# A change to a kernel

A Trainium2 kernel in raw Bass. Each change is traced through the code before it is run; then its result is given, and at the end why.

## The inputs

The reference program's inputs, by name, type and shape:

~~~text
L0_attn_a_x: float32 [8, 256, 128]
L0_attn_a_w_qkv: float32 [3072, 128]
L0_attn_a_w_out: float32 [128, 1024]
L0_attn_a_rel_bias: float32 [255, 16]
L0_attn_b_w_kv_down: float32 [128, 128]
L0_attn_b_w_kv_up: float32 [128, 2048]
L0_attn_b_w_q: float32 [128, 1024]
L0_attn_b_w_out: float32 [1024, 128]
L0_ffn_Wr: float32 [128, 8]
L0_ffn_br: float32 [8]
L0_ffn_ln_g: float32 [128]
L0_ffn_ln_b: float32 [128]
L0_ffn_W1: float32 [8, 128, 512]
L0_ffn_b1: float32 [8, 512]
L0_ffn_W2: float32 [8, 512, 128]
L0_ffn_b2: float32 [8, 128]
~~~

## The kernel

This version passes the check below. Parts that the changes do not touch are left out, as marked.

~~~python
from contextlib import ExitStack
import numpy as np
import concourse.bass as bass
from concourse import mybir
F32 = mybir.dt.float32
F32R = mybir.dt.float32r
I32 = mybir.dt.int32
U32 = mybir.dt.uint32
ALU = mybir.AluOpType
ACT = mybir.ActivationFunctionType
AX = mybir.AxisListType.X
NT = 16
NB = 8
NE = 8
NU = 8 * NB
CH = ((0, 12), (12, 16))
REGS = tuple(128 * (b - a) + 128 for a, b in CH)
XROWS = tuple(NE * r + 7 * 128 for r in REGS)
NS = tuple(b - a + 7 for a, b in CH)
F_OF = (0, NS[0])
# ... lines 21 to 26 stand in the diff
NOWHERE = 1 << 20
# ... lines 28 to 35 stand in the diff
    VALUES |= {8 * _b + 2 * _n - 2: (_b, _n) for _n in range(4)}
VALUE_NO = {v: i for i, v in enumerate(VALUES[s] for s in sorted(VALUES))}
NY = 8
NX = 24
BLOCKS = [[(k, min(16, r // 128 - k)) for k in range(0, r // 128, 16)] for r in XROWS]
# ... lines 41 to 55 stand in the diff
    return b if c == 0 and 0 <= b < NB else None
def pre_at(s, part, st):
    if s == PRE_0[part]:
        return 0 if st else None
    b = at(s, PRE[part])
    return b if b else None
def post_at(s, part):
    if s == LAST_POST[part]:
        return NB - 1
    b = at(s, POST[part])
    return b if b is not None and b < NB - 1 else None
def nrm1_by_dve(u):
    return u > NU - 4
def build(nc, t):
    pe, dve, act, pool, sp = nc.tensor, nc.vector, nc.scalar, nc.gpsimd, nc.sync
# ... lines 71 to 80 left out
    xs_dram = [[nc.dram_tensor(f"xs_scratch{st}{c}", (XROWS[c], 129), F32).ap() for c in range(2)] for st in range(2)]
    ys_dram = [nc.dram_tensor(f"ys_scratch{st}", (NT * 128, 128), F32).ap() for st in range(2)]
    x = sb("x", [128, NT, 128])
    w1 = sb("w1", [128, NE, WE])
    w2 = sb("w2", [128, NE * 4, 128])
# ... lines 86 to 88 left out
    posf = sb("posf", [128, 4])
    run = sb("run", [128, NE])
    bas, hot = sb("bas", [128, 4, NE]), sb("hot", [128, 4, NE])
    gmx, cnt = sb("gmx", [128, 4]), sb("cnt", [128, 64])
# ... lines 93 to 100 left out
    brb = sb("brb", [128, NE])
    wr = sb("wr", [128, NE])
# ... lines 103 to 107 left out
    lg = sb("lg", [128, NT, NE])
    iota_i = sb("iota_i", [128, 32], I32)
    iota_e = sb("iota_e", [128, NE])
# ... lines 111 to 120 left out
    f_xs = sb("f_xs", [128, NX, 129])
    f_ys = sb("f_ys", [128, NY, 128])
    f_xt = [sb(f"f_xt{i}", [128, 512]) for i in range(2)]
    f_e = [sb(f"f_e{i}", [128, NE]) for i in range(6)]
    f_g, f_g2 = sb("f_g", [128, NS[0], NE]), sb("f_g2", [128, NS[0], NE])
    f_k16 = sb("f_k16", [128, NE, 12])
    f_row, f_ri = sb("f_row", [128, NF]), sb("f_ri", [128, NF], I32)
    f_ei = sb("f_ei", [128, NF], I32)
    f_sub = sb("f_sub", [128, 12, NE])
# ... lines 130 to 169 left out
    d_xs = [sem(f"d_xs{g}") for g in range(NG)]
# ... lines 171 to 180 left out
    a_o, a_oTs, a_pTs, a_cnt, a_kd = (sem(n) for n in ("a_o", "a_oTs", "a_pTs", "a_cnt", "a_kd"))
    a_fx, a_fr, a_ge = (sem(n) for n in ("a_fx", "a_fr", "a_ge"))
    v_c = sem("v_c")
# ... lines 184 to 186 left out
    v_var0, v_var1, v_xh, v_res, v_ph, v_xn = (
        sem(n) for n in ("v_var0", "v_var1", "v_xh", "v_res", "v_ph", "v_xn"))
    v_lg, v_hot, v_used, v_pos = (sem(n) for n in ("v_lg", "v_hot", "v_used", "v_pos"))
    v_rowi, v_ei, v_gs, v_end = (sem(n) for n in ("v_rowi", "v_ei", "v_gs", "v_end"))
    v_fw, v_fy = sem("v_fw"), sem("v_fy")
    xv = t["x"].rearrange("b (s p) d -> p (b s) d", p=128)
# ... lines 193 to 198 stand in the diff
        ins.then_inc(p_set, 1)
        set_n[0] += 1
        pool.wait_ge(p_set, set_n[0])
        return set_n[0]
    setup(pool.memset(ident[:, :], 0.0))
    k_id = setup(pool.affine_select(out=ident[:, :], in_=ident[:, :], compare_op=ALU.not_equal, fill=1.0,
# ... lines 205 to 212 left out
    def pool_steps(st):
        U0, B0 = NU * st, NB * st
        to_send = []
        def send():
            j, r, b = to_send.pop(0)
            c = b >= NB - 2
            pool.wait_ge(d_empty[st][c], FILLS[c])
            pool.wait_ge(v_pos, NR * st + r + 1)
            pool.wait_ge(p_xn, B0 + b + 1)
            pool.indirect_dma_start(
                xs_dram[st][c], bass.IndirectOffsetOnAxis(ap=posi[:, j:j + 1].bitcast(U32), axis=0), xn[:, j, :], None
            ).then_inc(d_row[c], 16)
        def weigh(u):
# ... lines 226 to 228 left out
            for hh in range(1 if nrm1_by_dve(u) else 2):
                for it in range(2):
                    w = 128 if st and it == 0 else 256
                    q = slice(2 * hh + it, 2 * hh + it + 1)
                    i = pool.tensor_scalar(ring[:, hh, it, 0:w], ring[:, hh, it, 0:w], rs[:, q], 1.0,
                                           ALU.mult, ALU.mult)
            i.then_inc(p_nrm, 1)
        def back(n):
            pool.wait_ge(v_fy, NF * st + n + 1)
            pool.indirect_dma_start(
                ys_dram[st], bass.IndirectOffsetOnAxis(ap=f_xs[:, n % NX, 128:129].bitcast(U32), axis=0),
                f_ys[:, n % NY, :], None, bounds_check=NT * 128 - 1, oob_is_err=False).then_inc(d_ys[n % NY], 16)
        def step(s):
            n = s - F0
            if 3 <= s < NU + 3:
                weigh(s - 3)
            if (b := pre_at(s - 1, "a", st)) is not None:
                pool_pow(rstd, half[:, 0:2], v_var0, p_pow0, B0 + b + 1)
            if (b := at(s, 13)) is not None and b < NB - 1:
                pool_pow(r2, half[:, 0:4], v_var1, p_pow1, B0 + b + 1)
            if s == LAST_POST["sums"]:
                pool_pow(r2, half[:, 0:4], v_var1, p_pow1, B0 + NB)
            if (b := post_at(s, "a")) is not None:
                pool.wait_ge(v_xn, B0 + b + 1)
                if B0 + b == 0:
                    pool.wait_ge(d_ln, 48)
                xx = xn[:, 2 * b:2 * b + 2, 0:128]
                pool.tensor_tensor(xx, xx, bc2(lng), ALU.mult).then_inc(p_set, 1)
                set_n[0] += 1
                pool.wait_ge(p_set, set_n[0])
                pool.tensor_tensor(xx, xx, bc2(lnb), ALU.add).then_inc(p_xn, 1)
# ... lines 260 to 271 stand in the diff
        setup(pool.iota(iota_i[:, :], pattern=[[1, 32]], base=0, channel_multiplier=0))
        setup(pool.tensor_copy(iota_s[:, :], iota_i[:, 0:NS[0]]))
        setup(pool.tensor_scalar(iota_k[:, :], iota_i[:, 0:16], 128.0, 0.0, ALU.mult, ALU.add))
        k["iota"] = setup(pool.tensor_scalar(iota_e[:, :], iota_i[:, 0:NE], -1.0, float(NE), ALU.mult, ALU.add))
        setup(pool.memset(ones[:, :], 1.0))
        k["tri"] = setup(pool.affine_select(out=tri[:, :], in_=ones[:, :], compare_op=ALU.is_gt, fill=0.0,
# ... lines 278 to 285 left out
    def pool_program():
# ... lines 287 to 289 left out
        for s in range(OFF + STEPS):
            if s < STEPS:
                steps[0](s)
            if s >= OFF + min(PRE_0.values()):
# ... lines 294 to 300 left out
    def spare(use, done, n, bank=None):
        if bank is None:
            bank = turn.pop(0)
            turn.append(bank)
        bank_of[use] = bank
        return claim(bank, done, n)
# ... lines 307 to 317 left out
    def h_bank(n):
        return ps[1 + n % 2] if n < 20 else ps[4 + n % 2]
    def y_bank(n):
        if n < 3:
            return ps[5]
        if n % 2 == 0 or n == NF - 1:
# ... lines 324 to 329 stand in the diff
        def pre_b(b):
            PX = spare(("x", B0 + b), v_x, B0 + b + 1, None if B0 + b else 7)
            pe.wait_ge(v_xh, B0 + b + 1)
            for j in range(2):
                i = tr(PX[:, 128 * j:128 * j + 128], a_xh[:, j, :])
            i.then_inc(t_x, 1)
        def pre_c(b):
            PX = spare(("l", b), v_l, b + 1)
            pe.wait_ge(a_x, B0 + b + 1)
            pe.wait_ge(v_x, B0 + b + 1)
            if b == 0:
                pe.wait_ge(a_kd, 1)
                pe.wait_ge(v_kd, 1)
            three(PX[:, 0:256], kdh[:, :], kdl[:, :], a_xth[b % 2][:, :], a_xtl[b % 2][:, :]).then_inc(t_lat, 1)
# ... lines 344 to 350 left out
        def values(b, n):
            k = 4 * B0 + VALUE_NO[(b, n)] + 1
            j, half_ = n // 2, n % 2
            PX = spare(("v", st, b, n), a_vs, k)
# ... lines 355 to 360 left out
            three(PX[:, :], kH[b % 2][:, c], kL[b % 2][:, c], wvh[:, r], wvl[:, r]).then_inc(t_v, 1)
        def QK(u):
# ... lines 363 to 373 left out
            if U0 and u == 0:
                pe.wait_ge(v_wv, 3)
                pe.wait_ge(v_wo, 3)
                pe.wait_ge(v_res, NB)
# ... lines 378 to 381 left out
        def S(u):
            qk = a_qk[(U0 + u) % 2]
            pe.wait_ge(a_t, U0 + u + 1)
            for hh, bank in enumerate(((1, 2), (3, 7))[u % 2]):
                claim(bank, v_mn, 2 * (U0 + u) + hh + 1)
            for it in range(2):
                w = 128 if causal and it == 0 else 256
                for hh in range(2):
                    rows = slice(64 * hh, 64 * hh + 64)
                    i = pe.matmul(PS[u % 2][hh][:, 256 * it:256 * it + w], qk[rows, 128 * it:128 * it + 128],
                                  qk[rows, 256:256 + w], start=True, stop=True)
            i.then_inc(t_s, 1)
        def TR(u):
            ring = a_ring[(U0 + u) % 4]
            pe.wait_ge(p_nrm, U0 + u + 1)
            if nrm1_by_dve(u):
                pe.wait_ge(v_nrm, 3 * st + u - (NU - 4))
            for hh in range(2):
# ... lines 400 to 402 left out
                for jt in range(2):
                    for it in range(2):
                        if causal and jt > it:
                            continue
                        i = tr(bank[:, 256 * jt + 128 * it:256 * jt + 128 * it + 128],
                               ring[:, hh, it, 128 * jt:128 * jt + 128])
# ... lines 409 to 431 left out
        def out(b):
            PX = spare(("o", B0 + b), a_oTs, 7 * st + b + 1)
# ... lines 434 to 436 left out
            for c in range(8):
                i = three(PX[:, 0:256], wo[:, c, 0:128], wo[:, c, 128:256], a_oh[:, c, :], a_ol[:, c, :],
                          first=(c == 0), last=(c == 7))
            i.then_inc(t_out, 1)
        def out_2(b):
            PX = spare(("o2", B0 + b), v_res, NB * st + b + 1)
            pe.wait_ge(a_oTs, 7 * st + b + 1)
            for j in range(2):
                i = tr(PX[:, 128 * j:128 * j + 128], a_oT[:, 128 * j:128 * j + 128])
            i.then_inc(t_o2, 1)
        def out_last(*cs):
            b = NB - 1
            if cs[0] == 0:
                spare(("o", B0 + b), v_res, B0 + NB, 7)
            for c in cs:
                pe.wait_ge(a_o, (U0 + 8 * b + c + 2) // 2)
                pe.wait_ge(v_o, (U0 + 8 * b + c + 2) // 2)
                for j, bank in enumerate((ps[7], PT_)):
                    r = slice(128 * j, 128 * j + 128)
                    pe.matmul(bank[:, 0:256], a_oh[:, c, r], wo[:, c, :], start=(c == 0), stop=False)
                    i = pe.matmul(bank[:, 0:128], a_ol[:, c, r], wo[:, c, 0:128], start=False, stop=(c == 7))
            if cs[-1] == 7:
                i.then_inc(t_last, 1)
        def post_b(b):
            PX = spare(("p", B0 + b), a_pTs, B0 + b + 1)
            pe.wait_ge(v_ph, B0 + b + 1)
            for j in range(2):
                i = tr(PX[:, 128 * j:128 * j + 128], a_ph[:, j, :])
            i.then_inc(t_pp, 1)
        def post_c(b):
            PX = spare(("lg", B0 + b), v_lg, B0 + b + 1)
            pe.wait_ge(a_pTs, B0 + b + 1)
            if st == 0 and b == 0:
                pe.wait_ge(d_wr, 16)
            for j in range(2):
                i = pe.matmul(PX[:, 8 * j:8 * j + 8], a_pT[:, 128 * j:128 * j + 128], wr[:, :], start=True, stop=True)
            i.then_inc(t_lg, 1)
        def post_d(b):
            t0, t1 = ROUTED[b]
            n8 = 8 * (t1 - t0)
            r = NR * st + ROUTE_NO[b]
            PX = spare(("cnt", r), a_cnt, r + 1)
            pe.wait_ge(v_hot, r + 1)
            if r == 0:
                pe.wait_ge(p_set, k["tri"])
            h = hot[:, 0:t1 - t0, :].rearrange("p t e -> p (t e)")
            pe.matmul(PX[:, 0:n8], tri[:, :], h, start=True, stop=True)
            pe.matmul(PX[:, n8:2 * n8], ones[:, :], h, start=True, stop=True).then_inc(t_cnt, 1)
        def extra(s):
            for g in range(2 if s == 4 else 0):
                if g == 0:
                    pe.wait_ge(d_won, 16)
                bank = spare(("wo", g), v_wo, g + 1)
# ... lines 490 to 492 left out
        def XT(g):
            a0, a1 = GROUPS[g]
            bank = spare(("xt", st, g), a_fx, NG * st + g + 1, 3)
            pe.wait_ge(d_xs[g], 16 * (a1 - a0) * (st + 1))
            for n in range(a0, a1):
                i = tr(bank[:, 128 * (n - a0):128 * (n - a0) + 128], f_xs[:, n % NX, 0:128])
            i.then_inc(t_fx, 1)
        def H(n):
            g = GROUP_OF[n]
            j = n - GROUPS[g][0]
# ... lines 503 to 506 left out
                claim(1 + n % 2, a_fr, NF * st + n + 1)
            else:
                pe.wait_ge(a_fr, NF * st + n - 1)
            for f in range(4):
                r = slice(128 * f, 128 * f + 128)
                i = pe.matmul(h_bank(n)[:, r], f_w1[n % 4][:, r], f_xt[g % 2][:, 128 * j:128 * j + 128],
# ... lines 513 to 519 stand in the diff
            for f in range(4):
                i = pe.matmul(y_bank(n)[:, 0:128], f_ht[n % 3][:, 128 * f:128 * f + 128],
                              w2[:, bass.ds(e * 4 + f, 1), :].rearrange("p a n -> p (a n)"),
                              start=(f == 0), stop=(f == 3))
            i.then_inc(t_fy, 1)
        def begin():
# ... lines 526 to 539 left out
        def step(s):
            n = s - F0
            turn[:] = (7, 3) if s < 0 or s >= NU else (3, 7, 1, 2) if s % 2 else (1, 2, 3, 7)
            if 0 <= s < NU:
                QK(s)
            if s in VALUES:
                values(*VALUES[s])
            if (b := pre_at(s, "b", st)) is not None:
                pre_b(b)
            if st and (b := pre_at(s, "c", st)) is not None:
                pre_c(b)
            if (b := at(s, 13)) is not None and b < NB - 1:
                out_2(b)
            if s < NU:
                after(s)
            if 4 <= s < NU + 4:
                TR(s - 4)
            if 0 <= n < NF:
                H(n)
            if (b := at(s, 12)) is not None and b < NB - 1:
                out(b)
            if s % 2 and 1 <= s < NU:
                S(s - 1)
                S(s)
# ... lines 564 to 586 stand in the diff
        return begin, step
    def pe_program():
        begin, steps = zip(*(pe_steps(st) for st in range(2)))
        begin[0]()
        for s in range(OFF + STEPS):
            if s < STEPS:
                steps[0](s)
            if s >= OFF + min(PRE_0.values()):
                steps[1](s - OFF)
    def act_high(high, src, done, scale=None):
        act.activation(high, src, ACT.Copy, scale=1.0 if scale is None else scale).then_inc(done, 1)
# ... lines 598 to 602 left out
    def act_steps(st):
        causal = st == 1
        U0, B0 = NU * st, NB * st
        def inputs_free(b):
            g = B0 + b - 2
            if g >= 0:
                act.wait_ge(t_t, 8 * g + 8)
                act.wait_ge(t_v, 4 * (g // NB * NB) + VALUE_NO[(g % NB, 3)] + 1)
# ... lines 611 to 616 left out
        def pre_c(b):
            act.wait_ge(t_lat, b + 1)
            inputs_free(b)
            act_high(a_lth[b % 2][:, :], ps[bank_of[("l", b)]][:, 0:256], a_l)
        def keep(u):
            b, c = divmod(u, 8)
            act.wait_ge(t_pv, U0 + u + 2)
            if c == 0 and b:
                act.wait_ge(t_out, 7 * st + b)
            elif c == 0 and st:
                act.wait_ge(t_last, 1)
            act_high(a_oh[:, c:c + 2, :].rearrange("p c n -> p (c n)"), PO[:, :], a_o)
# ... lines 629 to 633 left out
        def values(b, n):
# ... lines 635 to 651 left out
        def expo(u, heads=(0, 1)):
            U = U0 + u
            ring, mn, sm = a_ring[U % 4], a_mn[U % 4], a_sm[U % 4]
            for hh in heads:
# ... lines 656 to 658 left out
                for it in range(2):
                    w = 128 if causal and it == 0 else 256
                    q = slice(2 * hh + it, 2 * hh + it + 1)
                    i = act.activation(ring[:, hh, it, 0:w], ring[:, hh, it, 0:w], ACT.Exp,
# ... lines 663 to 670 left out
        def post_b(b):
            act.wait_ge(t_pp, B0 + b + 1)
            if B0 + b:
                act.wait_ge(t_lg, B0 + b)
            act.copy(a_pT[:, :], ps[bank_of[("p", B0 + b)]][:, 0:256]).then_inc(a_pTs, 1)
        def post_d(b):
            n8 = 8 * (ROUTED[b][1] - ROUTED[b][0])
            r = NR * st + ROUTE_NO[b]
            act.wait_ge(t_cnt, r + 1)
            if r:
                act.wait_ge(v_used, r)
            act.copy(cnt[:, 0:2 * n8], ps[bank_of[("cnt", r)]][:, 0:2 * n8]).then_inc(a_cnt, 1)
# ... lines 683 to 691 left out
        def XT(g):
            n = 128 * (GROUPS[g][1] - GROUPS[g][0])
            act.wait_ge(t_fx, NG * st + g + 1)
            if NG * st + g >= 2:
                act.wait_ge(t_fh, NF * (st - (g < 2)) + GROUPS[g - 2][1])
# ... lines 697 to 706 left out
        def next_weights(n):
            if n == 12:
                act.wait_ge(d_bq, 16)
                act.wait_ge(t_t, NU)
                act_high(wqkh[:, 0:1024], bq[:, :], a_m, scale=-0.125)
            if n == 13:
                act.wait_ge(d_bu, 16)
                act_high(wqkh[:, 1024:2048], bu[:, 0:1024], a_m)
            if n == 15:
                act.wait_ge(t_v, 4 * NB)
                act_high(wvh[:, :], bu[:, 1024:2048], a_wv)
            if n == 17:
                act.wait_ge(d_bo, 16)
                act.wait_ge(t_last, 1)
                act_high(wo[:, :, 0:128], bo[:, :, :], a_wo)
            if n == 19:
                act.wait_ge(d_bkd, 16)
                act_high(kdh[:, :], bkd[:, :], a_kd)
        def gates(c):
            m = CH[c][1] - CH[c][0]
            act.wait_ge(v_gs, 2 * st + c + 1)
            act.activation(f_sub[:, 0:m, :], f_sub[:, 0:m, :], ACT.Exp).then_inc(a_ge, 1)
        def begin():
            products(0, 1)
            pre_b(0)
            products(2, 3)
            for g in range(2):
                act.wait_ge(t_wv, g + 1)
                act_high(wvh[:, 512 * g:512 * g + 512], ps[4 + g][:, :], a_wv)
        def step(s):
# ... lines 737 to 756 stand in the diff
                expo(s - 2, (0, 1) if s % 2 or s == NU else (0,))
            if (b := at(s, 12)) is not None and b < NB - 1:
# ... lines 759 to 764 stand in the diff
            if s >= NU:
                after(s)
            if st == 0:
                next_weights(n)
            if n in GATES:
                gates(GATES.index(n))
        def after(s):
            if (b := post_at(s, "b")) is not None:
                post_b(b)
            if (b := post_at(s, "d")) is not None and b in ROUTED:
                post_d(b)
            if st == 0:
                extra(s)
        return begin, step
    def act_program():
        for g in range(2):
            for j, w in enumerate((wqn, wkn)):
# ... lines 782 to 785 left out
        for s in range(OFF + STEPS):
            if s < STEPS:
                steps[0](s)
            if s >= OFF + min(PRE_0.values()):
# ... lines 790 to 796 left out
    v_n = [0]
    def V(ins):
        ins.then_inc(v_c, 1)
        v_n[0] += 1
        dve.wait_ge(v_c, v_n[0])
    def low(low_, src, high, ready, n, done, scale=None):
        dve.wait_ge(ready, n)
        if scale is None:
            dve.tensor_tensor(low_, src, high.bitcast(F32), ALU.subtract).then_inc(done, 1)
        else:
            dve.scalar_tensor_tensor(low_, src, scale, high.bitcast(F32), ALU.mult, ALU.subtract).then_inc(done, 1)
    def norm_a(src, st_, m, r, var):
        dve.bn_stats(st_[:, 0, :], src[:, 0, :])
        V(dve.bn_stats(st_[:, 1, :], src[:, 1, :]))
        dve.bn_aggr(m[:, 0, :], st_[:, 0, :])
        V(dve.bn_aggr(m[:, 1, :], st_[:, 1, :]))
        if r is r2:
            dve.tensor_scalar(r[:, 2:4], m[:, :, 1], 1.0 + EPS, EPS * EPS, ALU.mult, ALU.add)
        dve.tensor_scalar(r[:, 0:2], m[:, :, 1], EPS, None, ALU.add).then_inc(var, 1)
    def norm_b(dst, src, m, r, done):
        for j in range(2):
            i = dve.tensor_scalar(dst[:, j, :], src[:, j, :], m[:, j, 0:1], r[:, j:j + 1], ALU.subtract, ALU.mult)
        i.then_inc(done, 1)
    def by_tile(a, n):
        return a.rearrange("p (t e) -> p t e", e=1).broadcast_to((128, n, NE))
    def by_expert(a, n):
        return a.rearrange("p (t e) -> p t e", t=1).broadcast_to((128, n, NE))
    def choose(t0, t1):
        n = t1 - t0
        l, h, g = lg[:, t0:t1, :], hot[:, 0:n, :], gmx[:, 0:n]
        V(dve.tensor_reduce(g, l, AX, ALU.max))
        V(dve.tensor_tensor(h, l, by_tile(g, n), ALU.is_ge))
        V(dve.tensor_tensor(h, h, by_expert(iota_e[:, :], n), ALU.mult))
        V(dve.tensor_reduce(g, h, AX, ALU.max))
        dve.tensor_tensor(h, h, by_tile(g, n), ALU.is_equal).then_inc(v_hot, 1)
# ... lines 832 to 846 stand in the diff
    def add(st, j):
        dve.wait_ge(d_yt[BACK_OF[j]], 16 * (st + 1))
        return dve.scalar_tensor_tensor(x[:, j, :], xn[:, j, 0:128], gate[:, j:j + 1], x[:, j, :], ALU.mult, ALU.add)
    def table(st, h, it):
        if st:
            return b_cm[:, :] if it == 1 else b_cm[:, 128:256]
        if it == 1:
            return TA[:, 256 * h:256 * h + 256]
# ... lines 855 to 860 stand in the diff
            if st == 0:
                dve.wait_ge(*((d_x, 16) if b else (d_x0, 16)))
            else:
                add(0, 2 * b)
                V(add(0, 2 * b + 1))
            norm_a(x[:, 2 * b:2 * b + 2, :], stats, mv, rstd, v_var0)
# ... lines 867 to 873 left out
        def pre_c(b):
            low(a_ltl[b % 2][:, :], ps[bank_of[("l", b)]][:, 0:256], a_lth[b % 2][:, :], a_l, b + 1, v_l)
        def keep(u):
            c = u % 8
            low(a_ol[:, c:c + 2, :].rearrange("p c n -> p (c n)"), PO[:, :],
                a_oh[:, c:c + 2, :].rearrange("p c n -> p (c n)"), a_o, (U0 + u + 2) // 2, v_o)
        def S(u):
# ... lines 881 to 883 left out
            if st == 0 and u < 8:
# ... lines 885 to 887 left out
                V(dve.tensor_copy(e, v[:, :, 255:256].rearrange("p a b -> p (a b)")))
                V(dve.tensor_tensor(v, e.rearrange("p (a b) -> p a b", b=1).broadcast_to((128, 2, 256)), v,
# ... lines 890 to 894 left out
            for hh in range(2):
# ... lines 896 to 900 left out
                for it in range(2):
                    w = 128 if causal and it == 0 else 256
                    i = dve.tensor_tensor_reduce(
                        ring[:, hh, it, 0:w], bank[:, 256 * it:256 * it + w], table(st, 2 * c + hh, it), 1.0, BIG,
                        ALU.add, ALU.min, mn[:, 2 * hh + it:2 * hh + it + 1])
                i.then_inc(v_mn, 1)
        def weigh(u):
# ... lines 908 to 913 left out
            if nrm1_by_dve(u):
                dve.wait_ge(v_rs, U0 + u + 1)
                for it in range(2):
                    w = 128 if causal and it == 0 else 256
                    i = dve.tensor_scalar(ring[:, 1, it, 0:w], ring[:, 1, it, 0:w], rs[:, 2 + it:3 + it], 1.0,
                                          ALU.mult, ALU.mult)
# ... lines 920 to 931 left out
        def out_last():
            b = NB - 1
            xx = x[:, 2 * b:2 * b + 2, :]
            dve.wait_ge(t_last, st + 1)
            dve.tensor_tensor(xx[:, 0, :], ps[7][:, 0:128], xx[:, 0, :], ALU.add)
            V(dve.tensor_tensor(xx[:, 1, :], PT_[:, 0:128], xx[:, 1, :], ALU.add))
            dve.tensor_tensor(xx[:, 0, :], ps[7][:, 128:256], xx[:, 0, :], ALU.add)
            dve.tensor_tensor(xx[:, 1, :], PT_[:, 128:256], xx[:, 1, :], ALU.add).then_inc(v_res, 1)
            dve.wait_ge(v_res, B0 + b + 1)
            norm_a(xx, s2, m2, r2, v_var1)
        def out_2(b):
            xx = x[:, 2 * b:2 * b + 2, :]
            dve.wait_ge(t_o2, 7 * st + b + 1)
            dve.tensor_tensor(xx, ps[bank_of[("o2", B0 + b)]][:, 0:256].rearrange("p (a d) -> p a d", a=2), xx,
                              ALU.add).then_inc(v_res, 1)
        def sums(b):
# ... lines 948 to 957 left out
        def post_c(b):
# ... lines 959 to 961 left out
            dve.tensor_tensor(
                lg[:, 2 * b:2 * b + 2, :],
                ps[bank_of[("lg", B0 + b)]][:, 0:16].rearrange("p (t e) -> p t e", t=2),
                brb[:, :].rearrange("p (t e) -> p t e", t=1).broadcast_to((128, 2, NE)), ALU.add).then_inc(v_lg, 1)
            if b in ROUTED:
                dve.wait_ge(v_lg, B0 + b + 1)
                choose(*ROUTED[b])
# ... lines 969 to 975 left out
        def index(c, part):
            ns, m, reg = NS[c], CH[c][1] - CH[c][0], REGS[c]
            of = slice(F_OF[c], F_OF[c] + ns)
            tot, tiles, ends = f_e[0], f_e[1], f_e[4]
            tile, keys = iota_s[:, 0:ns], f_k16[:, :, 0:m]
            g, g2, ef = f_g[:, 0:ns, :], f_g2[:, 0:ns, :], f_ef[:, 0:ns]
            if part == 0:
                V(dve.scalar_tensor_tensor(tot[:, :], iota_s[:, 0:NE], -float(reg), run[:, :], ALU.mult, ALU.add))
                V(dve.tensor_tensor(keys, tot[:, :].rearrange("p (e k) -> p e k", k=1).broadcast_to((128, NE, m)),
                                    iota_k[:, 0:m].rearrange("p (e k) -> p e k", e=1).broadcast_to((128, NE, m)),
                                    ALU.is_gt))
                V(dve.tensor_reduce(tiles[:, :], keys, AX, ALU.add))
                a = tiles
                for o, d in zip((f_e[2], f_e[3], ends), (1, 2, 4)):
                    dve.tensor_copy(o[:, 0:d], a[:, 0:d])
                    V(dve.tensor_tensor(o[:, d:], a[:, d:], a[:, 0:NE - d], ALU.add))
                    a = o
            if part == 1:
                V(dve.tensor_scalar(f_e[5][:, :], tiles[:, :], -128.0, float(reg), ALU.mult, ALU.add))
                V(dve.tensor_tensor(g, tile.rearrange("p (s e) -> p s e", e=1).broadcast_to((128, ns, NE)),
                                    ends[:, :].rearrange("p (s e) -> p s e", s=1).broadcast_to((128, ns, NE)),
                                    ALU.is_ge))
                V(dve.tensor_tensor(g2, g, f_e[5][:, :].rearrange("p (s e) -> p s e", s=1).broadcast_to((128, ns, NE)),
                                    ALU.mult))
                V(dve.tensor_reduce(f_row[:, of], g2, AX, ALU.add))
                V(dve.scalar_tensor_tensor(f_row[:, of], tile, 128.0, f_row[:, of], ALU.mult, ALU.add))
                dve.tensor_copy(f_ri[:, of], f_row[:, of]).then_inc(v_rowi, 1)
            if part == 2 or c == 0 and part == 1:
                V(dve.tensor_reduce(ef, g, AX, ALU.add))
                V(dve.tensor_scalar(ef, ef, float(NE - 1), None, ALU.min))
                dve.tensor_copy(f_ei[:, of], ef).then_inc(v_ei, 1)
        def W(n):
            if n in F_OF:
                dve.wait_ge(v_ei, 2 * st + (n > 0) + 1)
# ... lines 1010 to 1016 stand in the diff
        def Y(n):
            dve.wait_ge(t_fy, NF * st + n + 1)
            before = st * len(range(n % NY, NF, NY)) + n // NY
            if before:
                dve.wait_ge(d_ys[n % NY], 16 * before)
            dve.tensor_tensor(f_ys[:, n % NY, :], y_bank(n)[:, 0:128], f_w1[n % 4][:, 512:640], ALU.add
                              ).then_inc(v_fy, 1)
        def next_weights(n):
            if n == 13:
                low(wqkl[:, 0:1024], bq[:, :], wqkh[:, 0:1024], a_m, 5, v_m, scale=-0.125)
            if n == 14:
                low(wqkl[:, 1024:2048], bu[:, 0:1024], wqkh[:, 1024:2048], a_m, 6, v_m)
            if n == 16:
                low(wvl[:, :], bu[:, 1024:2048], wvh[:, :], a_wv, 3, v_wv)
            if n == 18:
                low(wo[:, :, 128:256], bo[:, :, :], wo[:, :, 0:128], a_wo, 3, v_wo)
            if n == 20:
                low(kdl[:, :], bkd[:, :], kdh[:, :], a_kd, 1, v_kd)
        def gates(c):
            j0, j1 = CH[c]
            m = j1 - j0
            G, sub = gate[:, j0:j1], f_sub[:, 0:m, :]
            V(dve.tensor_reduce(G, lg[:, j0:j1, :], AX, ALU.max))
            dve.tensor_tensor(sub, lg[:, j0:j1, :], by_tile(G, m), ALU.subtract).then_inc(v_gs, 1)
            dve.wait_ge(a_ge, 2 * st + c + 1)
            V(dve.tensor_reduce(G, sub, AX, ALU.add))
            V(dve.reciprocal(G, G))
# ... lines 1044 to 1051 left out
                low(wvl[:, r], ps[4 + g][:, :], wvh[:, r], a_wv, g + 1, v_wv)
        def step(s):
            n = s - F0
            if s == 0:
                if st == 0:
                    dve.wait_ge(p_set, k["iota"])
# ... lines 1058 to 1064 stand in the diff
            if st and (b := pre_at(s, "c", st)) is not None:
                pre_c(b)
            if (b := at(s, 13)) is not None and b < NB - 1:
                out_2(b)
            if st == 0:
                extra(s)
            if s < NU and (b := post_at(s, "a")) is not None:
                post_a(b)
            if 4 <= s < NU + 4:
                TR(s - 4)
            if s < NU and (b := post_at(s, "a")) is not None:
                post_a2(b)
            if s % 2 and 3 <= s < NU:
                weigh(s - 3)
            if (b := at(s, 13)) is not None and b < NB - 1:
                sums(b)
            if (b := pre_at(s, "a2", st)) is not None:
                pre_a2(b)
            if s % 2 and 1 <= s < NU:
                S(s - 1)
                S(s)
            if s % 2 and 3 <= s < NU:
# ... lines 1087 to 1094 stand in the diff
                W(0)
                W(1)
            if 0 <= n < NF - 2:
                W(n + 2)
# ... lines 1099 to 1104 stand in the diff
                place(*ROUTED[b], NR * st + ROUTE_NO[b])
            if s in INDEX:
# ... lines 1107 to 1119 stand in the diff
        if j + 1 == BACK[BACK_OF[j]][1]:
            i.then_inc(v_end, 1)
    def dve_program():
        begin, steps = zip(*(dve_steps(st) for st in range(2)))
        begin[0]()
        for s in range(OFF + STEPS):
            if s < STEPS:
                steps[0](s)
            if s >= OFF + min(PRE_0.values()):
                steps[1](s - OFF)
        for j in range(*CH[1]):
            finish(j)
    def fill(st, c):
        rows = xs_dram[st][c].rearrange("(k p) d -> p k d", p=128)
        for k, n in BLOCKS[c]:
            sp.dma_start(rows[:, k:k + n, :], padt[:, :].rearrange("p (k d) -> p k d", k=1).broadcast_to((128, n, 129))
                         ).then_inc(d_empty[st][c], 16)
    def gather(st, c):
        sp.wait_ge(v_rowi, 2 * st + c + 1)
        sp.wait_ge(d_row[c], 16 * (CH[c][1] - CH[c][0]) * (st + 1))
        if st:
            for i in range(NY):
# ... lines 1142 to 1152 stand in the diff
        for g, (j0, j1) in enumerate(BACK):
            if CH[c][0] <= j0 < CH[c][1] and not (st and g == len(BACK) - 1):
                sp.dma_start(xn[:, j0:j1, 0:128], ysv[st][:, j0:j1, :]).then_inc(d_yt[g], 16)
    def sp_program():
        sp.dma_start(x[:, 0:2, :], xv[:, 0:2, :]).then_inc(d_x0, 16)
        for g in range(2):
            for j, w in enumerate((wqn, wkn)):
                sp.dma_start(w[0:64, 4 * g:4 * g + 4, :], wq3[j, :, 8 * g:8 * g + 7:2, :]).then_inc(d_wqk[g], 16)
        sp.dma_start(wvn[0:64, :, :], wq3[2, :, 0::2, :]).then_inc(d_wv, 16)
        sp.dma_start(a_T[:, 0:4, :], t["bias"][:, 0:4, :]).then_inc(d_T[0], 16)
        sp.dma_start(won[:, :], t["w_out_a"]).then_inc(d_won, 16)
        sp.dma_start(x[:, 2:16, :], xv[:, 2:16, :]).then_inc(d_x, 16)
        sp.dma_start(a_T[:, 4:16, :], t["bias"][:, 4:16, :]).then_inc(d_T[1], 16)
        sp.dma_start(wr[:, :], t["Wr"]).then_inc(d_wr, 16)
        for dst, src, n in ((lng, "ln_g", 128), (lnb, "ln_b", 128), (brb, "br", NE)):
            sp.dma_start(dst[:, :], t[src].rearrange("(a d) -> a d", a=1).broadcast_to((128, n))).then_inc(d_ln, 16)
        sp.wait_ge(p_set, k["padt"])
        sp.wait_ge(v_mn, 4)
        fill(0, 0)
        fill(0, 1)
        for f in range(4):
            sp.dma_start(w1[:, :, 640 + f:641 + f], t["b1"][:, 128 * f:128 * f + 128].rearrange("e (p a) -> p e a", a=1),
                         allow_slow_non_contiguous=True).then_inc(d_w, 16)
        sp.dma_start(w1[:, :, 512:640], t["b2"].rearrange("(a e) d -> a e d", a=1).broadcast_to((128, NE, 128))
                     ).then_inc(d_w, 16)
        for e in range(NE):
            sp.dma_start(w1[:, e, 0:512], t["W1"][e]).then_inc(d_w, 16)
            sp.dma_start(w2[:, 4 * e:4 * e + 4, :], t["W2"][e].rearrange("(c p) d -> p c d", p=128)).then_inc(d_w, 16)
# ... lines 1181 to 1183 left out
        sp.wait_ge(t_pv, NU)
        sp.dma_start(bq[:, :], t["w_q"]).then_inc(d_bq, 16)
        sp.dma_start(bu[:, :], t["w_kv_up"]).then_inc(d_bu, 16)
        sp.dma_start(bkd[:, :], t["w_kv_down"]).then_inc(d_bkd, 16)
        sp.dma_start(bo[:, :, :], t["w_out_b"].rearrange("(c p) n -> p c n", p=128)).then_inc(d_bo, 16)
# ... lines 1189 to 1195 left out
        for g, (j0, j1) in enumerate(BACK[:-1]):
            sp.wait_ge(v_end, g + 1)
            sp.dma_start(ov[:, j0:j1, :], x[:, j0:j1, :]).then_inc(d_out, 16)
        sp.wait_ge(d_out, 16 * len(BACK))
# ... lines 1200 to 1212 left out
def kernel(**inputs):
# ... lines 1214 to 1224 left out
    index = np.minimum(127 + np.arange(256)[None, :] - np.arange(128)[:, None], 254)
    give("bias", np.ascontiguousarray(rel[index].transpose(0, 2, 1)))
# ... lines 1227 to 1230 left out
~~~

## The check

Each version is built for the chip and then run in the instruction-level simulator with its race detector on. The run must end, and the outputs must be finite and agree with the reference within bounds. A version can fail by a data race, a semaphore race, a deadlock, NaN or inf, wrong values, a read of memory that it has not written, or a refusal by the build. The simulator fills memory that was never written with NaN and refuses most reads of bytes that still belong to an earlier tile.

## Change 1, to the kernel above

~~~diff
--- before.py
+++ after.py
@@ -21,6 +21,7 @@
 NF = sum(NS)
 GROUPS = [(4 * g, min(4 * g + 4, NS[0])) for g in range(5)] + [(NS[0] + 4 * g, min(NS[0] + 4 * g + 4, NF)) for g in range(3)]
 NG = len(GROUPS)
+FIRST_OF = {a: g for g, (a, b) in enumerate(GROUPS)}
 GROUP_OF = {n: g for g, (a, b) in enumerate(GROUPS) for n in range(a, b)}
 BACK = ((0, 4), (4, 8), (8, 12), (12, 14), (14, 16))
 BACK_OF = {j: g for g, (a, b) in enumerate(BACK) for j in range(a, b)}
@@ -28,8 +29,8 @@
 EPS = 1e-5
 BIG = 3.0e38
 MASKED = 1.0e30
-ROUTED = {1: (0, 4), 3: (4, 8), 5: (8, 12), 7: (12, 16)}
-ROUTE_NO = {1: 0, 3: 1, 5: 2, 7: 3}
+ROUTED = {1: (0, 4), 3: (4, 8), 5: (8, 12), 6: (12, 14), 7: (14, 16)}
+ROUTE_NO = {b: r for r, b in enumerate(ROUTED)}
 NR = len(ROUTED)
 VALUES = {0: (0, 0), 1: (0, 1), 2: (0, 2), 4: (0, 3)}
 for _b in range(1, NB):
@@ -41,15 +42,16 @@
 FILLS = [16 * len(b) for b in BLOCKS]
 D_W = 5 + 2 * NE
 LAST = {NU + 1: (0, 1, 2, 3), NU + 2: (4, 5), NU + 4: (6, 7)}
+LAST_KEEP = NU + 3
 F0 = NU + 1
 OFF = F0 + NF
 STEPS = F0 + NF + 3
 PRE = {"a": -7, "a2": -5, "b": -4, "c": -3}
 PRE_0 = {"a": -6, "a2": -4, "b": -3, "c": -2}
-LAST_POST = {"sums": 69, "a": 70, "b": 71, "c": 72, "lg": 73, "d": 75, "place": 75}
+LAST_POST = {"sums": 68, "a": 69, "b": 70, "c": 70, "lg": 71, "d": 71, "place": 72}
 POST = {"a": 14, "b": 15, "c": 16, "lg": 16, "d": 18, "place": 18}
 GATES = (15, 25)
-INDEX = {60: (0, 0), 61: (0, 1), 76: (1, 0), 77: (1, 1), 78: (1, 2)}
+INDEX = {60: (0, 0), 62: (0, 1), 73: (1, 0), 74: (1, 1), 75: (1, 2)}
 WE = 512 + 128 + 4
 def at(s, lag):
     b, c = divmod(s - lag, 8)
@@ -193,6 +195,10 @@
     ov = t["out"].rearrange("b (s p) d -> p (b s) d", p=128)
     wq3 = t["w_qkv"].rearrange("(d c h) x -> c d h x", c=3, h=16)
     ysv = [d.rearrange("(s p) d -> p s d", p=128) for d in ys_dram]
+    def load(engine, values, a, b, most):
+        return nc.values_load_multi_w_load_instructions(
+            values[0:1, a:b], engines={engine}, min_val=0, max_val=most,
+            skip_runtime_bounds_check_because="the index bounds it: experts by a minimum, rows by the chunk's size")[1]
     bank_of = {}
     set_n = [0]
     def setup(ins):
@@ -260,12 +266,12 @@
             for _ in range(2):
                 if to_send and s <= NU and (s % 2 == 0 or s > 56):
                     send()
+            if (b := post_at(s, "place")) is not None and b in ROUTED:
+                to_send.extend((j, ROUTE_NO[b], b) for j in range(*ROUTED[b]))
+                while to_send and b >= NB - 2:
+                    send()
             if 0 <= n - 2 < NF:
                 back(n - 2)
-            if (b := post_at(s, "place")) is not None and b in ROUTED:
-                to_send.extend((j, ROUTE_NO[b], b) for j in range(*ROUTED[b]))
-                while to_send and b == NB - 1:
-                    send()
         return step
     k = {}
     def constants():
@@ -324,6 +330,7 @@
             return ps[6]
         return ps[5] if n < 18 else ps[0]
     def pe_steps(st):
+        experts = [None] * 4
         causal = st == 1
         U0, B0 = NU * st, NB * st
         kH, kL = (a_lth, a_ltl) if st else (a_xth, a_xtl)
@@ -513,7 +520,9 @@
                               start=True, stop=True)
             i.then_inc(t_fh, 1)
         def Y(n):
-            e = nc.values_load(f_ei[0:1, n:n + 1], engines={mybir.EngineType.PE}, min_val=0, max_val=NE - 1, skip_runtime_bounds_check_because='kept in range by min')
+            if n in FIRST_OF:
+                experts[0:4] = load(mybir.EngineType.PE, f_ei, *GROUPS[FIRST_OF[n]], NE - 1)
+            e = experts[n - GROUPS[GROUP_OF[n]][0]]
             pe.wait_ge(a_fr, NF * st + n + 1)
             if n:
                 pe.wait_ge(v_fy, NF * st + (n if y_bank(n) is y_bank(n - 1) else n - 1))
@@ -564,23 +573,23 @@
             if s % 2 and 5 <= s < NU + 4:
                 PV(s - 5)
                 PV(s - 4)
-            if s == LAST_POST["d"]:
-                post_d(NB - 1)
+            if s in LAST:
+                out_last(*LAST[s])
+            if s == LAST_POST["b"]:
+                post_b(NB - 1)
             if 2 <= n < NF + 2:
                 Y(n - 2)
-            if s in LAST:
-                out_last(*LAST[s])
             for g in range(NG):
                 if n == max(GROUPS[g][0] - 2, -1):
                     XT(g)
             if s >= NU:
                 after(s)
         def after(s):
-            if (b := post_at(s, "b")) is not None:
+            if (b := post_at(s, "b")) is not None and b < NB - 1:
                 post_b(b)
             if (b := post_at(s, "c")) is not None:
                 post_c(b)
-            if (b := post_at(s, "d")) is not None and b in ROUTED and b < NB - 1:
+            if (b := post_at(s, "d")) is not None and b in ROUTED:
                 post_d(b)
             if st == 0:
                 extra(s)
@@ -737,20 +746,24 @@
             n = s - F0
             if NU < s < NU + 2:
                 expo(s - 2)
-            if s % 2 == 0 and 6 <= s < NU + 5:
+            if s % 2 == 0 and 6 <= s < LAST_KEEP:
                 keep(s - 6)
             if 0 <= s < NU:
                 T(s)
             if s % 2 and 3 <= s < NU:
+                if st and (b := pre_at(s, "c", st)) is not None:
+                    pre_c(b)
+                after(s)
                 expo(s - 3, (1,))
             if s in VALUES:
                 values(*VALUES[s])
             if (b := pre_at(s, "b", st)) is not None:
                 pre_b(b)
-            if st and (b := pre_at(s, "c", st)) is not None:
-                pre_c(b)
-            if s < NU:
-                after(s)
+            if not (s % 2 and 3 <= s < NU):
+                if st and (b := pre_at(s, "c", st)) is not None:
+                    pre_c(b)
+                if s < NU:
+                    after(s)
             if 4 <= s < NU + 4:
                 TR(s - 4)
             if 2 <= s <= NU:
@@ -759,6 +772,8 @@
                 out(b)
             if 0 <= n < NF:
                 relu(n)
+            if s == LAST_KEEP:
+                keep(NU - 2)
             for g in range(NG):
                 if n == max(GROUPS[g][0] - 2, -1):
                     XT(g)
@@ -832,15 +847,16 @@
     def place(t0, t1, r):
         n = t1 - t0
         c = cnt[:, 0:16 * n].rearrange("p (a t e) -> p a t e", a=2, e=NE)
+        V(dve.tensor_copy(bas[:, 0, :], run[:, :]))
         dve.wait_ge(a_cnt, r + 1)
-        V(dve.tensor_copy(bas[:, 0, :], run[:, :]))
-        for j in range(1, n + 1):
-            V(dve.tensor_tensor(bas[:, j, :] if j < n else run[:, :], c[:, 1, j - 1, :], bas[:, j - 1, :], ALU.add))
-        b = bas[:, 0:n, :]
-        dve.tensor_tensor(b, c[:, 0, :, :], b, ALU.add).then_inc(v_used, 1)
+        for j in range(1, n):
+            V(dve.tensor_tensor(bas[:, j, :], c[:, 1, j - 1, :], bas[:, j - 1, :], ALU.add))
+        dve.tensor_tensor(run[:, :], c[:, 1, n - 1, :], bas[:, n - 1, :], ALU.add).then_inc(v_c, 1)
+        v_n[0] += 1
+        V(dve.tensor_tensor(c[:, 0, :, :], c[:, 0, :, :], bas[:, 0:n, :], ALU.add))
+        V(dve.tensor_tensor(c[:, 0, :, :], c[:, 0, :, :], hot[:, 0:n, :], ALU.mult))
+        dve.tensor_reduce(posf[:, 0:n], c[:, 0, :, :], AX, ALU.add).then_inc(v_used, 1)
         dve.wait_ge(v_used, r + 1)
-        V(dve.tensor_tensor(b, b, hot[:, 0:n, :], ALU.mult))
-        V(dve.tensor_reduce(posf[:, 0:n], b, AX, ALU.add))
         dve.tensor_copy(posi[:, t0:t1], posf[:, 0:n]).then_inc(v_pos, 1)
     def start_rows(c):
         V(dve.tensor_scalar(run[:, :], iota_s[:, 0:NE], float(REGS[c]), None, ALU.mult))
@@ -855,6 +871,7 @@
         o = TA[:, 256 * h + 128:256 * h + 256]
         return bass.AP(o.tensor, o.offset, [list(o.ap[0]), [4096 - 256 * h - 128, 2], [1, 128]])
     def dve_steps(st):
+        experts = [None] * 4
         causal = st == 1
         U0, B0 = NU * st, NB * st
         def pre_a(b):
@@ -1010,7 +1027,9 @@
             if n == 0:
                 dve.wait_ge(v_mn, 2 * (U0 + NU))
                 dve.wait_ge(d_w, 16 * D_W)
-            e = nc.values_load(f_ei[0:1, n:n + 1], engines={mybir.EngineType.DVE}, min_val=0, max_val=NE - 1, skip_runtime_bounds_check_because='kept in range by min')
+            if n in FIRST_OF:
+                experts[0:4] = load(mybir.EngineType.DVE, f_ei, *GROUPS[FIRST_OF[n]], NE - 1)
+            e = experts[n - GROUPS[GROUP_OF[n]][0]]
             if NF * st + n >= 4:
                 dve.wait_ge(v_fy, NF * st + n - 3)
             dve.tensor_copy(f_w1[n % 4][:, :], w1[:, bass.ds(e, 1), :].rearrange("p a n -> p (a n)")).then_inc(v_fw, 1)
@@ -1058,7 +1077,7 @@
                 start_rows(0)
             if NU < s < NU + 3:
                 weigh(s - 3)
-            if s % 2 == 0 and 6 <= s < NU + 5:
+            if s % 2 == 0 and 6 <= s < LAST_KEEP:
                 keep(s - 6)
             if (b := pre_at(s, "b", st)) is not None:
                 pre_b(b)
@@ -1087,8 +1106,12 @@
                 weigh(s - 2)
             if (b := pre_at(s, "a", st)) is not None:
                 pre_a(b)
+            if s == LAST_KEEP:
+                keep(NU - 2)
             if s == LAST_POST["sums"]:
                 out_last()
+            if s > NU:
+                routes(s)
             if 0 <= n - 2 < NF:
                 Y(n - 2)
             if n == -1:
@@ -1099,6 +1122,16 @@
             if s >= NU and (b := post_at(s, "a")) is not None:
                 post_a(b)
                 post_a2(b)
+            if s <= NU:
+                routes(s)
+            if st == 0:
+                next_weights(n)
+            if n in GATES:
+                gates(GATES.index(n))
+            if st and 25 <= n < 31:
+                finish(2 * (n - 25))
+                finish(2 * (n - 25) + 1)
+        def routes(s):
             if (b := post_at(s, "lg")) is not None:
                 post_c(b)
             if (b := post_at(s, "place")) is not None and b in ROUTED:
@@ -1107,13 +1140,6 @@
                 index(*INDEX[s])
                 if INDEX[s] == (0, 1):
                     start_rows(1)
-            if st == 0:
-                next_weights(n)
-            if n in GATES:
-                gates(GATES.index(n))
-            if st and 25 <= n < 31:
-                finish(2 * (n - 25))
-                finish(2 * (n - 25) + 1)
         return begin, step
     def finish(j):
         i = add(1, j)
@@ -1142,11 +1168,11 @@
                 sp.wait_ge(d_ys[i], 16 * len(range(i, NF, NY)))
         for g, (a0, a1) in enumerate(GROUPS):
             if F_OF[c] <= a0 < F_OF[c] + NS[c]:
+                rows = load(mybir.EngineType.SP, f_ri, a0, a1, XROWS[c] - 128)
                 for n in range(a0, a1):
                     if n >= NX:
                         sp.wait_ge(d_ys[(n - NX) % NY], 16 * (st * len(range((n - NX) % NY, NF, NY)) + (n - NX) // NY + 1))
-                    r = sp.value_load(f_ri[0:1, n:n + 1], min_val=0, max_val=XROWS[c] - 128)
-                    sp.dma_start(f_xs[:, n % NX, :], xs_dram[st][c][bass.ds(r, 128), :]).then_inc(d_xs[g], 16)
+                    sp.dma_start(f_xs[:, n % NX, :], xs_dram[st][c][bass.ds(rows[n - a0], 128), :]).then_inc(d_xs[g], 16)
     def results(st, c):
         for i in range(NY):
             sp.wait_ge(d_ys[i], 16 * (st * len(range(i, NF, NY)) + len(range(i, F_OF[c] + NS[c], NY))))
~~~

### Trace

1. Hunks in order.
 - `FIRST_OF`: maps a group's first index to its group.
 - `ROUTED`, `ROUTE_NO`: block 7's route of four tiles becomes routes for blocks 6 and 7, two tiles each; `NR` goes from 4 to 5. Touches `hot`, `cnt`, `v_hot`, `v_used`, `v_pos`, `t_cnt`, `a_cnt`.
 - `LAST_KEEP`, `LAST_POST`, `INDEX`: new step numbers.
 - `load`: up to four registers at once from `f_ei` or `f_ri`.
 - Pool: route sends move ahead of `back`, at once for b >= 6.
 - PE: expert loads by group; `out_last` and `post_b(7)` move before `Y`; `post_d` runs from `after` for every routed block.
 - ACT: `after` and `pre_c` move earlier on odd steps; the last `keep` moves to step 67, after `relu`.
 - DVE: `place` rewritten; loads by group; `routes(s)` split out; last `keep` moved.
 - SP: row registers loaded by group.

2. Constants: NS = (19, 11), NF = 30, F0 = 65, OFF = 95. GROUPS are (0,4), (4,8), (8,12), (12,16), (16,19), (19,23), (23,27), (27,30). Does `experts[0:4] = load(...)` break on the three-wide group (16,19)? The slice assignment shrinks the list to three entries, and the next four-wide load restores it. The index `n - GROUPS[GROUP_OF[n]][0]` is at most 2 there. No fault.

3. Are group loads made before their values exist? Chunk 0 of `f_ei` is written whole at step 62 and chunk 1 at step 75. `W` waits `dve.wait_ge(v_ei, 2 * st + (n > 0) + 1)` at n = 0 and 19, and groups do not cross chunks. On SP, `sp.wait_ge(v_rowi, 2 * st + c + 1)` stands before the loads. PE's own wait in `H` lies partly in omitted lines. The internals of the loading helper are not printed, so nothing is concluded from them.

4. `place` with n = 2: `cnt[:, 0:32]` is viewed as (2, 2, 8), matching the copy of 2*n8 = 32 columns. The write to `run` adds to `v_c` and `v_n` without its own wait, but the following `V` waits for a total that includes it, so both have finished. The in-place sum and multiply on `c[:, 0]` each go through `V`. `v_used` now fires on the reduce, the last reader of `cnt`, and ACT's `act.wait_ge(v_used, r)` protects the next copy. The final `posi` copy waits for `v_used`. Sound.

5. Route order: block 5 places at step 58, `start_rows(1)` follows index (0,1) at 62, block 6 chooses at 64 and places at 66, block 7 chooses at 71 and places at 72, and index (1,0) is at 73. `hot` is rewritten at 71, after the place at 66 has waited for `a_cnt`. `run` is complete when indexed.

6. `keep` and `out_last`: `LAST` is {65: (0,1,2,3), 66: (4,5), 68: (6,7)}. c = 4, 5 need `a_o` and `v_o` at 31, from `keep(60)` at step 66; `PV(60)` and `PV(61)` ran at 65, so this is met. c = 6, 7 need 32, from `keep(62)` at 67, after `PV(62)` and `PV(63)` at 67. By these waits alone the accumulation runs from PE step 65 to step 68.

7. Which bank does that accumulation hold? At step 65, `spare(("o", B0 + b), v_res, B0 + NB, 7)` assigns bank 7 with completion condition v_res >= 8 (st = 0). The eighth `v_res` increment comes only from `out_last` on DVE: `out_2` gives seven, for b < NB - 1. That `out_last` begins with `dve.wait_ge(t_last, st + 1)`, and PE raises `t_last` only under `if cs[-1] == 7`, at step 68.

8. Does PE ask for a spare bank between 65 and 68? `post_at(s, "d")` gives block 6 when (s - 18) / 8 = 6, at s = 66. Block 6 is now in `ROUTED`, so `after(66)` calls `post_d(6)`, which runs `PX = spare(("cnt", r), a_cnt, r + 1)` with r = 3 and no bank named. Formerly block 6 was not routed, so this call did not exist.

9. Which bank does it get? Step 66 starts with `turn[:] = (7, 3) if s < 0 or s >= NU ...`, and `spare` takes `turn.pop(0)`. Could something take bank 7 earlier in that step, leaving 3? At s = 66: no `QK`; no `VALUES` entry (the largest key is 60); no `pre_b`; no `out`, `out_2` or `S`; `out_last(4, 5)` skips its `spare` because cs[0] is 4; `post_b(7)` is at 70; n = 1 matches no `XT`, which names bank 3 anyway. `post_b` and `post_c` give nothing at 66, and the other stream's steps begin only at 89. So the pop returns 7.

10. What does claiming bank 7 do? The body of `claim` is left out. Its printed use shows its role: callers pass the semaphore and value that mark the end of the new use, as in `claim(bank, v_mn, 2 * (U0 + u) + hh + 1)`, and `H` has `claim(...)` in one branch and an explicit `pe.wait_ge(a_fr, ...)` in the other. It makes PE wait for the bank's previous user's condition and records the new one. The previous user is `out_last`, so PE waits at step 66 for v_res >= 8.

11. Follow that wait. PE is stopped before its step 68, so `out_last(6, 7)` never issues and `t_last` stays 0. DVE cannot reach the `v_res` increment in `out_last`. It is held even earlier: `place(6)` at DVE step 66 waits for a_cnt >= 4, which ACT raises after t_cnt 4, which PE's stopped `post_d(6)` would give. The circle closes whatever the timing.

12. Could the outcome differ if `claim` did not wait? Then `pe.matmul(PX[:, 0:n8], tri[:, :], h, start=True, stop=True)` would overwrite columns 0:16 of a bank holding a partial sum. The Trainium skill's PSUM page says a starting matmul clears the written bits over the whole bank in the quadrants it touches, so the later c = 6, 7 matmuls would overwrite rather than add. That is a fault too, but the callers' use points to the wait.

13. Remaining places: Pool's immediate sends at 66 and 72 wait on `v_pos`, which on DVE comes ahead of `Y`, so they add no separate circle. ACT's `after` runs once per step in either branch. `post_b(7)` at PE 70 waits on DVE work of step 69, which needs PE no later than 69.

14. Ranking: the bank 7 claim at PE step 66 of the first stream is met first and on every schedule. Forecast: PE stops there, the other engines run dry behind it, and the kernel hangs.

Verdict before the run: it deadlocks (chance of passing: 4 in 100).

### Result

The version deadlocked.

~~~text
DeadlockException: Deadlock detected!
simulate(): machine quiescent with 11 timeline(s) still parked — deadlock:
  Core 0: ACT waits for PE, PE waits for DVE, DVE waits for ACT.
  Core 0: ACT is stuck at I-10498 (EventSemaphore, just before kernel.py:691): t_cnt (Sem163) is 3 and must be >= 4. PE I-3925 (Matmult, kernel.py:491) would add 1, but comes 2 instructions after I-3923, where PE is stuck; 6 more instructions would add to it.
  Core 0: PE is stuck at I-3923 (EventSemaphore, just before kernel.py:490): v_res (Sem199) is 7 and must be >= 8. DVE I-13517 (TensorTensor, kernel.py:956) would add 1, but comes 18 instructions after I-13471, where DVE is stuck; 8 more instructions would add to it.
  Core 0: DVE is stuck at I-13471 (TensorTensor, kernel.py:853): a_cnt (Sem179) is 3 and must be >= 4. ACT I-10499 (TensorCopy, kernel.py:691) would add 1, but comes 1 instruction after I-10498, where ACT is stuck; 6 more instructions would add to it.
  Core 0: SP is stuck at I-16073 (DMACopy, kernel.py:1211): t_pv (Sem157) is 62 and must be >= 64. PE I-39
~~~

## Trying a fix

Steps 8 to 11 found it. PE's stuck wait for v_res (7, needs 8) is `post_d(6)` claiming bank 7 from `out_last`; DVE's `a_cnt` and ACT's `t_cnt` waits, both 3 of 4, close the circle. The SP line is cut. Naming bank 3, free after `XT(0)`, keeps the early route.

~~~diff
--- before.py
+++ after.py
@@ -483,5 +483,5 @@
             n8 = 8 * (t1 - t0)
             r = NR * st + ROUTE_NO[b]
-            PX = spare(("cnt", r), a_cnt, r + 1)
+            PX = spare(("cnt", r), a_cnt, r + 1, 3 if b == NB - 2 else None)
             pe.wait_ge(v_hot, r + 1)
             if r == 0:
~~~

At step 66 bank 3 was last claimed by `XT(0)` at step 64, whose `a_fx` ACT raises without step 66. Bank 7 keeps its sums until v_res reaches 8. `XT(1)` at step 67 then waits for a_cnt 4, which ACT gives at 66. The new risk is an order fault after step 66, where the first run never came: blocks' tighter steps 68 to 75, and the second stream. The printed order shows no circle there, but left-out lines remain. Chance of passing: 80 in 100.

The patched version passed the check.

The pass confirms the cure: bank 7 keeps its partial sums until DVE's `out_last` has read them, and both streams finish. The patch keeps block 6's early route. It gives up some freedom on bank 3, where `XT(1)` now waits for ACT's copy of the counts. Moving only PE's `post_d(6)` past step 68 would not serve: ACT's `post_d(6)` at step 66 waits for its counts and stands ahead of `keep(62)` at step 67, which `out_last(6, 7)` at PE step 68 needs. The patched version was not run on a chip.

## Why change 1 failed

A bank may be claimed again only if its release does not depend on work that the claiming engine issues later. The rule comes from the code's waits and the message.

Formerly block 6 had no route, and the one late `post_d` stood at step 75, past the last `out_last`.

A chip would hang too, since the semaphore waits cannot be met; the Trainium skill's page on debugging hangs lists unsatisfiable waits as a cause (not run).

The trace in hindsight. The forecast before the first run was right. Steps 7 to 11 decided it.

Step 12 is false in "the later c = 6, 7 matmuls would overwrite rather than add". After the second count matmul only columns 16:32 have their bits set. There every later matmul adds onto counts; elsewhere the first overwrites and the rest, c = 7 included, add. The patched version gives block 6's counts bank 3, so that clash is gone.

Step 10 inferred the body of `claim`, which is left out; PE stuck on `v_res` at 7 settles that it waits. `t_pv` at 62 fits PE stopping before step 67. Step 3 left the loading helper's internals open; the patched version's pass shows that the group loads give usable values here, not how the helper works.

To carry over. When a use of a rotating PSUM bank is added or moved to another step, work out which bank it pops there, and whether that bank's release depends on work the same engine issues later.
